# A change to a kernel

A Trainium2 kernel in Tile. Each change is traced through the code before it is run; then its result is given, and at the end why.

## The inputs

From the reference program:

~~~python
kernel_name = 'mk_cond_resid_d4_seqx_r8_717b29'
~~~

The reference program's inputs, by name, type and shape:

~~~text
x: float32 [32, 32, 512]
itok_B_0_15: int32 [32]
itok_B_0_2: int32 [32]
itok_B_3_7: int32 [32]
itok_Bx16_0_63: int32 [32, 16]
itok_B_207_1644: int32 [32]
L0_cond_weights: float32 [16, 32, 32]
L1_cond_W: float32 [512, 512]
L1_cond_lora_A: float32 [5, 512, 32]
L1_cond_lora_B_w: float32 [512, 32]
L2_cond_weight: float32 [8, 512, 512]
L3_cond_Wq: float32 [4096, 512]
L3_cond_Wk: float32 [1024, 512]
L3_cond_Wv: float32 [1024, 512]
L3_cond_Wo: float32 [512, 4096]
L3_cond_q_norm_w: float32 [128]
L3_cond_k_norm_w: float32 [128]
L3_cond_k_cache: float32 [64, 32, 8, 128]
L3_cond_v_cache: float32 [64, 32, 8, 128]
~~~

## The kernel

This version passes the check below. Parts that the changes do not touch are left out, as marked.

~~~python
from contextlib import ExitStack, nullcontext
from types import SimpleNamespace
import numpy as np
import concourse.bass as bass
import concourse.tile as tile
from concourse import mybir
from concourse.bass import ds
from concourse.masks import make_identity
from concourse._compat import with_exitstack
F32 = mybir.dt.float32
I32 = mybir.dt.int32
AF = mybir.ActivationFunctionType
ALU = mybir.AluOpType
AX = mybir.AxisListType
PSUM = bass.MemoryType.PSUM
DRAM = bass.MemoryType.DRAM
P = 128
B, S, HID = 32, 32, 512
D, HQ, HK = 128, 32, 8
REP = HQ // HK
PAGES, PSIZE, NPP = 64, 32, 16
L = NPP * PSIZE
LT = L + S
NT = B * S // P
BT = P // S
KC = HID // P
NS, NL, R = 16, 5, 32
LORA_SCALING = 16 / 32
SCALE = 1.0 / float(np.sqrt(D))
EPS = 1e-6
NCH = (HQ + 2 * HK) // REP
HALF = HQ // 2
NP = NT // 2
KH = KC // 2
QUAD = 4
AHEAD = 8
VS_BUFS = 2
LATE = 12
N_LOW = 9
C_BT, C_SEQ, C_TOK, C_LAB, C_COND = 0, 128, 160, 168, 176
N_INT = 184
PI = 3.1415925
HALF_PI = float(np.float32(np.pi / 2))
INV_2PI = float(np.float32(1.0 / (2.0 * np.pi)))
ROUND = 12582912.0
PI_A = 6.28125
PI_B = float(np.round((2.0 * np.pi - PI_A) * 2.0**20) / 2.0**20)
PI_C = float(2.0 * np.pi - PI_A - PI_B)
@with_exitstack
def cond_resid_kernel(
# ... lines 51 to 57 left out
    lora_a: bass.AP,
    lora_b: bass.AP,
    w_adapt: bass.AP,
    w_qkv: bass.AP,
# ... lines 62 to 67 left out
):
    nc = tc.nc
    H2 = D // 2
    const = ctx.enter_context(tc.tile_pool(name="const", bufs=1))
    dram = ctx.enter_context(tc.tile_pool(name="scratch", bufs=1, space=DRAM))
    q_d = dram.tile([B, D, HQ * S], F32, name="q_d")
    k_d = dram.tile([B, D, HK * S], F32, name="k_d")
    v_d = dram.tile([B * S, HK * D], F32, name="v_d")
    x_d = dram.tile([NT, P, HID], F32, name="x_d")
    o_d = dram.tile([P, HQ, HID], F32, name="o_d")
    r_d = dram.tile([REP, B * S, 2, QUAD], F32, name="r_d")
    pm_i = const.tile([P, 1], I32, name="pm_i")
    nc.gpsimd.iota(pm_i, pattern=[[0, 1]], base=0, channel_multiplier=1)
    pm_m = const.tile([P, 1], I32, name="pm_m")
    nc.vector.tensor_scalar(pm_m, pm_i, S - 1, None, ALU.bitwise_and)
    pm = const.tile([P, 1], F32, name="pm")
    nc.vector.tensor_copy(pm, pm_m)
    first_part = ctx.enter_context(ExitStack())
    xip = first_part.enter_context(tc.tile_pool(name="a_xi", bufs=1, side="right"))
    xs = xip.tile([P, NT, HID], F32, name="xs")
    ii = xip.tile([P, N_INT], I32, name="ii")
    nc.sync.dma_start(out=ii, in_=ints)
    pk = xip.tile([1, B], I32, name="pk")
    def load_x(t: int):
        nc.sync.dma_start(out=xs[:, t, :], in_=x[t * P : (t + 1) * P, :])
    load_x(0)
    nc.sync.dma_start(out=pk, in_=pick[:, :B])
    ident = const.tile([P, P], F32, name="ident")
    make_identity(nc, ident)
    v_idx = const.tile([P, B * L // P], I32, name="v_idx")
    c_idx = xip.tile([P, NT], I32, name="c_idx")
    rows_known = nc.vector.tensor_scalar(
        c_idx, ii[:, C_COND : C_COND + NT], float(S), pm, ALU.mult, ALU.add
    )
    eps_t = const.tile([P, 1], F32, name="eps_t")
    eps_q = const.tile([P, 1], F32, name="eps_q")
    half_pi = const.tile([P, 1], F32, name="half_pi")
    warm = const.tile([P, 1], F32, name="warm")
    key_i = const.tile([P, LT], mybir.dt.int16, name="key_i")
    len_f = const.tile([P, B], F32, name="len_f")
    def constants():
        with tc.issue_after(rows_known.ins):
            constant_values()
    def constant_values():
        nc.vector.tensor_scalar(
            v_idx, ii[:, C_BT : C_BT + B * L // P], float(PSIZE), pm, ALU.mult, ALU.add
        )
        nc.gpsimd.memset(eps_t, EPS)
        nc.gpsimd.memset(eps_q, EPS * D)
        nc.gpsimd.memset(half_pi, HALF_PI)
        nc.gpsimd.iota(
            key_i[:, :L],
            pattern=[[1, L]],
# ... lines 121 to 124 left out
        nc.vector.tensor_copy(len_f, ii[:, C_SEQ : C_SEQ + B])
    picked = []
    def dma_picked(dst: bass.AP, src: bass.AP, number: bass.AP, shape: str):
        with tc.issue_after(picked[-8]) if len(picked) >= 8 else nullcontext():
            row = nc.values_load(
                number,
                engines=(nc.sync.engine,),
                min_val=0,
                max_val=src.shape[0] - 1,
                skip_runtime_bounds_check_because="rows are drawn from the array's own range",
            )
        ins = nc.sync.dma_start(out=dst, in_=src[ds(row, 1)].rearrange(shape))
        picked.append(ins.ins)
    pages_of = {}
    def load_table(b: int):
        pages_of[b] = const.tile([1, NPP], I32, tag="pages", name=f"pages_{b}", bufs=4)
        at = B + b * NPP
        nc.sync.dma_start(out=pages_of[b], in_=pick[:, at : at + NPP])
    class Picked:
        def __init__(self, eng, src: bass.AP, table, dsts, shape: str):
            self.eng, self.src, self.table, self.dsts, self.shape = eng, src, table, dsts, shape
            self.rows = []
            self.name(AHEAD)
        def name(self, count: int):
            n = len(self.rows)
            _, rows = nc.values_load_multi_w_load_instructions(
                self.table[0:1, n : n + count],
                engines=(self.eng.engine,),
                min_val=0,
                max_val=self.src.shape[0] - 1,
                skip_runtime_bounds_check_because="rows are drawn from the array's own range",
            )
            self.rows += rows
        def transfer(self, part):
            for n, out in list(enumerate(self.dsts))[part]:
                row = self.src[ds(self.rows[n], 1)].rearrange(self.shape)
                self.eng.dma_start(out=out, in_=row)
                if n + 1 == len(self.rows) < len(self.dsts):
                    self.name(AHEAD)
    homes, kts, vts, vns, qts, rqs = {}, {}, {}, {}, {}, {}
    def open_home(i: int):
        homes[i] = ctx.enter_context(tc.tile_pool(name=f"home_{i}", bufs=1, side="right"))
    def load_keys(b: int):
        pool = homes[b % 2]
        kt = pool.tile([P, NPP + 1, HK * PSIZE], F32, tag="kt", name=f"kt_{b}")
        kts[b] = kt
    mask = const.tile([P, LT], F32, name="mask")
    def see_keys(b: int):
        nc.vector.tensor_scalar(
            mask, key_i, len_f[:, b : b + 1], 1.0e30, ALU.is_ge, ALU.mult
        )
    def load_new_keys(b: int):
        nc.sync.dma_start(out=kts[b][:, NPP, :], in_=k_d[b])
    def load_queries(b: int, q: int):
        qts[b, q] = qp.tile([P, HALF * S], F32, tag="qt", name=f"qt_{b}_{q}")
        nc.sync.dma_start(
            out=qts[b, q], in_=q_d[b][:, q * HALF * S : (q + 1) * HALF * S]
        )
    def load_inverses(b: int):
        rqs[b] = const.tile([P, 2, QUAD], F32, tag="rq", name=f"rq_{b}", bufs=2)
        nc.sync.dma_start(out=rqs[b], in_=r_d[:, b * S : (b + 1) * S])
    def page_keys(b: int):
        return [kts[b][:, n, :] for n in range(NPP)]
    K_SHAPE = "a d x -> d (a x)"
    named = {}
    def load_page(b: int, n: int):
        if n == 0:
            named[b] = Picked(nc.sync, k_cache, pages_of.pop(b), page_keys(b), K_SHAPE)
        named[b].transfer(slice(n, n + 1))
    def load_value_chunk(b: int, c: int):
        if c == 0:
            vts[b] = homes[b % 2].tile([P, L // P, HK * D], F32, tag="vt", name=f"vt_{b}")
        at = b * (L // P) + c
        nc.gpsimd.indirect_dma_start(
            out=vts[b][:, c, :],
            out_offset=None,
            in_=v_cache,
            in_offset=bass.IndirectOffsetOnAxis(ap=v_idx[:, at : at + 1], axis=0),
        )
    def load_new_values(b: int):
        vn = vnp.tile([P, HK // QUAD, D], F32, tag="vn", name=f"vn_{b}")
        vns[b] = vn
        for u in range(QUAD):
            nc.sync.dma_start(
                out=vn[u * S : (u + 1) * S, :, :],
                in_=v_d[b * S : (b + 1) * S, :].rearrange("s (q u d) -> u s q d", u=QUAD, d=D)[u],
            )
    pa = ctx.enter_context(ExitStack())
    wqps = {}
    xp = pa.enter_context(tc.tile_pool(name="a_x", bufs=1))
    wqps[1] = pa.enter_context(tc.tile_pool(name="a_wq1", bufs=1))
    vsp = pa.enter_context(tc.tile_pool(name="a_vs", bufs=VS_BUFS))
    wqps[0] = wqps[1]
    turn = pa.enter_context(ExitStack())
    wp = turn.enter_context(tc.tile_pool(name="a_w", bufs=1))
    sump = turn.enter_context(tc.tile_pool(name="a_s", bufs=1))
    pairs = {0: turn.enter_context(tc.tile_pool(name="a_pair0", bufs=1))}
    banks = ctx.enter_context(ExitStack())
    ps_m = banks.enter_context(tc.tile_pool(name="a_m", bufs=4, space=PSUM))
    turn_n = banks.enter_context(ExitStack())
    ps_n = turn_n.enter_context(tc.tile_pool(name="a_n", bufs=2, space=PSUM))
    flips = pa.enter_context(ExitStack())
    ps_tr = flips.enter_context(tc.tile_pool(name="a_tr", bufs=2, space=PSUM, side="right"))
    taken = []
    def accumulator(name: str, long: bool = False):
        taken.append(name)
        pool = ps_m if long or len(taken) % 3 else ps_n
        return pool.tile([P, HID], F32, tag="mm", name=name)
    x3_all = xp.tile([P, KC, NT * P], F32, name="x3t")
    def x3t(t: int):
        return x3_all[:, :, t * P : (t + 1) * P]
    cw = wp.tile([P, 2, NT, D], F32, name="cw")
    sw = wp.tile([P, 2, NT, D], F32, name="sw")
    ws = {}
    def load_qkv(c: int, eng=nc.sync):
        ws[c] = wqps[c % 2].tile([P, KC, HID], F32, tag="wq", name=f"wq_{c}")
        eng.dma_start(out=ws[c], in_=w_qkv[c])
    def project_part(ps, c: int, t: int, k: int, cols=slice(0, HID)):
        nc.tensor.matmul(
            ps[:, cols],
            x3t(t)[:, k, :],
            ws[c][:, k, cols],
            start=(k == 0),
            stop=(k == KC - 1),
        )
    def copy_values(ps, c: int, t: int):
        vs = vsp.tile([P, HID], F32, tag="vs", name=f"vs_{c}_{t}")
        nc.scalar.copy(vs, ps)
        return vs
    def store_values(vs, c: int, t: int, eng):
        c0 = (c - (HQ + HK) // REP) * HID
        eng.dma_start(out=v_d[t * P : (t + 1) * P, c0 : c0 + HID], in_=vs)
    def project(c: int, t: int, slots=()):
        ps = accumulator(f"qkv_{c}_{t}", True)
        for k in range(KC):
            project_part(ps, c, t, k)
        for slot in slots:
            flush(slot)
        store_values(copy_values(ps, c, t), c, t, nc.gpsimd)
    PAIRS = [(HQ // REP, HQ // REP + 1)] + [(c, c + 1) for c in range(0, HQ // REP, 2)]
    SET = [0, 1, 0, 1, 0]
    w_of, t_of = {}, {}
    def load_pair(i: int, parts=range(4)):
        if i not in w_of:
            w_of[i] = pairs[SET[i]].tile(
                [P, 2, KC, HID], F32, tag=f"w_{SET[i]}", name=f"w_pair_{i}"
            )
        for part in parts:
            half, n = divmod(part, 2)
            ks = slice(half * KH, (half + 1) * KH)
            nc.sync.dma_start(out=w_of[i][:, n, ks], in_=w_qkv[PAIRS[i][n], :, ks])
    def weight_sum(i: int, n: int, eng, halves=slice(0, KH)):
        w = w_of[i]
        if i not in t_of:
            t_of[i] = turned_pairs[SET[i]].tile(
# ... lines 280 to 290 left out
    x_sums = sump.tile([P, NP, 4, KH, P], F32, name="x_sums")
    def token_sums(p: int):
        a, b = x3t(2 * p), x3t(2 * p + 1)
        s1, s2, s3, s4 = (x_sums[:, p, n] for n in range(4))
        nc.gpsimd.tensor_tensor(s1, b[:, :KH], b[:, KH:], ALU.add)
        nc.gpsimd.tensor_tensor(s2, s1, a[:, :KH], ALU.subtract)
        nc.gpsimd.tensor_tensor(s3, a[:, :KH], b[:, :KH], ALU.subtract)
        nc.gpsimd.tensor_tensor(s4, a[:, KH:], s2, ALU.subtract)
    def product(ps, i: int, p: int, m: int, more: bool = False):
        a, b, w, d = x3t(2 * p), x3t(2 * p + 1), w_of[i], t_of[i]
        of, by = {
# ... lines 302 to 309 left out
        for k in range(KH):
            nc.tensor.matmul(
                ps,
                of[:, k],
                by[:, k],
                start=(not more and k == 0),
                stop=(k == KH - 1),
                skip_group_check=more,
            )
    roots_of = {}
    def unit(n: int, c: int, t: int):
        return SimpleNamespace(n=n, c=c, t=t, q=c < HQ // REP, i=0 if c < HQ // REP else 1)
    def formed(u, a, b, eng):
        u.x = tp.tile([P, REP, D], F32, tag="x", name=f"x_{u.c}_{u.t}", bufs=5)
        eng.tensor_tensor(u.x.rearrange("p h d -> p (h d)"), a, b, ALU.add)
    factors = {}
    def load_factors(n: int, i: int, p: int):
        t = slice(2 * p, 2 * p + 2)
        f = ps_c.tile([P, 2, 2, D], F32, tag="f", name=f"factors_{n}")
        nc.scalar.copy(f[:, 0], cw[:, i, t, :])
        nc.scalar.copy(f[:, 1, :, :H2], sw[:, i, t, :H2])
        factors[n] = f
    def by_cos(u):
        u.a = tp.tile([P, REP, D], F32, tag="ra", name=f"ra_{u.c}_{u.t}", bufs=5)
        w = factors[u.n][:, 0, u.t % 2, :]
        nc.vector.tensor_tensor(
            u.a, u.x, w.unsqueeze(1).to_broadcast([P, REP, D]), ALU.mult
        )
    def by_sin(u, half: int):
        if half == 0:
            u.s = tp.tile([P, REP, D], F32, tag="rs", name=f"rs_{u.c}_{u.t}", bufs=3)
            eng, to, of, w = nc.vector, slice(0, H2), slice(H2, D), factors[u.n][:, 1, u.t % 2, :H2]
        else:
            eng, to, of, w = nc.gpsimd, slice(H2, D), slice(0, H2), sw[:, u.i, u.t, H2:]
        eng.tensor_tensor(
            u.s[:, :, to], u.x[:, :, of], w.unsqueeze(1).to_broadcast([P, REP, H2]), ALU.mult
        )
    def rotated(u):
        nc.gpsimd.tensor_tensor(u.a, u.a, u.s, ALU.add)
    def squares(u, hs=range(REP)):
        if not u.q:
# ... lines 351 to 353 left out
        if (half, u.t) not in roots_of:
            roots_of[half, u.t] = tp.tile(
                [P, REP, QUAD], F32, tag=f"rq_{u.t}", name=f"rq_{half}_{u.t}"
            )
        for h in hs:
            junk = tp.tile([P, D], F32, tag="sq", name=f"sq_{u.c}_{u.t}_{h}", bufs=2)
# ... lines 360 to 363 left out
    def query_roots(half: int, t: int):
        r = roots_of[half, t]
        nc.scalar.activation(r, r, AF.Sqrt, bias=eps_q)
    def query_inverses(half: int, t: int):
        r = roots_of[half, t]
        nc.vector.reciprocal(r, r)
    def store_inverses(half: int, t: int):
        nc.sync.dma_start(
            out=r_d[:, t * P : (t + 1) * P, half, :].rearrange("r x g -> x r g"),
            in_=roots_of.pop((half, t)),
        )
    def key_sums(u):
        u.ss = tp.tile([P, REP], F32, tag="ss", name=f"ss_{u.c}_{u.t}", bufs=4)
        nc.vector.tensor_reduce(u.ss, u.x, AX.X, ALU.add)
    def key_roots(u):
        nc.scalar.activation(u.ss, u.ss, AF.Sqrt, bias=eps_t, scale=1.0 / D)
    def key_inverses(u):
        nc.vector.reciprocal(u.ss, u.ss)
    def key_scales(u, eng):
        if eng is nc.gpsimd:
            eng.tensor_tensor(
                u.a, u.a, u.ss.unsqueeze(2).to_broadcast([P, REP, D]), ALU.mult
            )
            return
        for h in range(REP):
            nc.scalar.activation(
                u.a[:, h, :], u.a[:, h, :], AF.Copy, scale=u.ss[:, h : h + 1]
            )
    turned_heads = {}
    def turn_heads(u):
        key = u.n, u.t
        st = turned_heads.pop(key, None)
        last = st is not None
        if not last:
            st = turned_heads[key] = tp.tile(
# ... lines 399 to 412 left out
        for j in range(BT):
            r = slice(j * S, (j + 1) * S)
            nc.sync.dma_start(
                out=dst[u.t * BT + j, :, x0 : x0 + 2 * REP * S].rearrange(
                    "(k d) x -> d k x", d=S
# ... lines 418 to 421 left out
    BLOCKS = []
    def at(slot: int, do, *args):
        todo.setdefault(slot, []).append((do, args))
    M_ORDER = (1, 5, 2, 6, 3, 7, 4)
    def block(n: int, i: int, p: int):
# ... lines 427 to 432 left out
        def begin(m):
            if m in (2, 4):
                pool = ps_n
            else:
                pool = ps_m
            return pool.tile([P, HID], F32, tag="mm", name=f"m{m}_{i}_{p}")
        def out_of(name, ps, tag, bufs):
            t = rp.tile([P, HID], F32, tag=tag, name=f"{name}_{i}_{p}", bufs=bufs)
            nc.scalar.copy(t, ps)
            setattr(b, name, t)
        def mm(m):
# ... lines 444 to 453 left out
            else:
                product(b.Z if m == 3 else b.X, i, p, m, True)
        V, G = nc.vector, nc.gpsimd
        at(g + 1, lambda: out_of("r1", b.X, "r", 2))
# ... lines 458 to 497 left out
            half, odd = divmod(c1, QUAD)
            if odd == QUAD - 1:
                for t in (2 * p, 2 * p + 1):
                    at(g + 12, query_roots, half, t)
                    at(g + 13, query_inverses, half, t)
                    at(g + 13, store_inverses, half, t)
        else:
            for u, o in ((u11, 5), (u12, 7), (u22, 10), (u21, 11)):
                at(g + o, squares, u)
                at(g + o + 1, key_sums, u)
                at(g + o + 2, key_roots, u)
                at(g + o + 2, key_inverses, u)
                at(g + o + 3, key_scales, u, G if u is u22 else nc.scalar)
                at(g + o + 4, turn_heads, u)
        if n + 1 < len(BLOCKS):
            at(g + 6, load_factors, n + 1, 0 if BLOCKS[n + 1][0] else 1, BLOCKS[n + 1][1])
        return mm
    def flush(slot: int):
        for do, args in todo.pop(slot, ()):
            do(*args)
    with ExitStack() as p1:
        w1p = p1.enter_context(tc.tile_pool(name="a1_w", bufs=1, side="right"))
        wap = p1.enter_context(tc.tile_pool(name="a1_wa", bufs=8, side="right"))
        sp = p1.enter_context(tc.tile_pool(name="a1_t", bufs=2, side="right"))
        wb = w1p.tile([P, KC, HID], F32, name="wb")
        nw = w1p.tile([P, 2, D], F32, name="nw")
        fr = w1p.tile([P, H2], F32, name="fr")
        la = w1p.tile([P, KC, NL * R], F32, name="la")
        lb = w1p.tile([P, HID], F32, name="lb")
        nc.gpsimd.memset(lb, 0.0)
        ones = w1p.tile([P, HID], F32, name="ones")
        nc.vector.memset(ones, 1.0)
        quarter = w1p.tile([P, BT], F32, name="quarter")
        nc.vector.tensor_reduce(
            quarter, ident.rearrange("p (j s) -> p j s", j=BT), AX.X, ALU.add
        )
        mgs, x1ts, lows, x2ts, was = {}, {}, {}, {}, {}
        wide = [w1p.tile([P, P], F32, name=f"low_{i}") for i in range(3)]
        for low in wide:
            nc.gpsimd.memset(low, 0.0)
        def gather_mix(t: int):
            mg = sp.tile([P, S], F32, tag="mg", name=f"mg_{t}", bufs=4)
            nc.gpsimd.indirect_dma_start(
                out=mg,
                out_offset=None,
                in_=w_mix,
                in_offset=bass.IndirectOffsetOnAxis(ap=c_idx[:, t : t + 1], axis=0),
            )
            mgs[t] = mg
        mds = {}
        def mixers(t: int):
            md = sp.tile([P, BT, S], F32, tag="md", name=f"md_{t}", bufs=3)
            nc.vector.tensor_tensor(
                md,
                mgs.pop(t).unsqueeze(1).to_broadcast([P, BT, S]),
                quarter.unsqueeze(2).to_broadcast([P, BT, S]),
                ALU.mult,
            )
            mds[t] = md.rearrange("p j s -> p (j s)")
            nc.vector.tensor_tensor(mds[t], mds[t], ident, ALU.add)
        def mix(t: int):
            md = mds.pop(t)
            px = ps_tr.tile([P, KC, P], F32, tag="tr", name=f"x1t_ps_{t}")
            for k in range(KC):
                nc.tensor.matmul(
                    px[:, k, :], xs[:, t, k * P : (k + 1) * P], md, start=True, stop=True
                )
            x1ts[t] = sp.tile([P, KC, P], F32, tag="x1t", name=f"x1t_{t}", bufs=3)
            nc.scalar.copy(x1ts[t], px)
        def transposed(t: int, dst: bass.AP, name: str):
            pt = ps_tr.tile([P, KC, P], F32, tag="tr", name=f"{name}_ps_{t}")
            for k in range(KC):
                nc.tensor.transpose(pt[:, k, :], xs[:, t, k * P : (k + 1) * P], ident)
            nc.scalar.copy(dst, pt)
        lab = w1p.tile([P, NT], F32, name="lab")
        which = w1p.tile([P, NT, NL], F32, name="which")
        def low_1(t: int):
            plo = ps_m.tile([P, HID], F32, tag="mm", name=f"low_ps_{t}")[:, : NL * R]
            for k in range(KC):
                nc.tensor.matmul(
                    plo, x1ts[t][:, k, :], la[:, k, :], start=(k == 0), stop=(k == KC - 1)
                )
            picked = sp.tile([P, NL, R], F32, tag="picked", name=f"picked_{t}", bufs=1)
            nc.vector.tensor_tensor(
                picked,
                plo.rearrange("p (l r) -> p l r", l=NL),
                which[:, t, :].unsqueeze(2).to_broadcast([P, NL, R]),
                ALU.mult,
            )
            lows[t] = wide[t % 3]
            nc.vector.tensor_reduce(
                lows[t][:, :R], picked.rearrange("p l r -> p r l"), AX.X, ALU.add
            )
        def base(t: int):
            xt = x1ts.pop(t)
            pb = accumulator(f"base_{t}")
            for k in range(KC):
                nc.tensor.matmul(pb, xt[:, k, :], wb[:, k, :], start=(k == 0), stop=False)
                if k == KC - 2:
                    plt = ps_tr.tile([P, P], F32, tag="tr", name=f"lowt_ps_{t}")
                    nc.tensor.transpose(plt, lows.pop(t), ident)
                    lowt = sp.tile([P, P], F32, tag="lowt", name=f"lowt_{t}")
                    nc.scalar.mul(lowt, plt, LORA_SCALING)
            nc.tensor.matmul(pb, lowt, lb, start=False, stop=True)
            nc.vector.tensor_copy(xs[:, t, :], pb)
        def flip_2(t: int):
            x2ts[t] = sp.tile([P, KC, P], F32, tag="x2t", name=f"x2t_{t}")
            transposed(t, x2ts[t], "x2t")
        def load_adapt(b: int):
            was[b] = wap.tile([P, KC, HID], F32, tag="wa", name=f"wa_{b}")
            dma_picked(was[b], w_adapt, pk[0:1, b : b + 1], "a p k o -> p (a k) o")
        def adapt(t: int):
            xt = x2ts.pop(t)
            pa2 = accumulator(f"adapt_{t}")
            for k in range(KC):
                for j in range(BT):
                    r = slice(j * S, (j + 1) * S)
                    nc.tensor.matmul(
                        pa2[r, :],
                        xt[:, k, r],
                        was[t * BT + j][:, k, :],
                        start=(k == 0),
                        stop=(k == KC - 1),
                    )
            nc.vector.tensor_tensor(xs[:, t, :], xs[:, t, :], pa2, ALU.add)
        def angles():
            pos = w1p.tile([P, NT], F32, name="pos")
            with tc.issue_after(rows_known.ins):
                nc.vector.tensor_copy(pos, ii[:, C_TOK : C_TOK + NT])
            nc.vector.tensor_scalar(pos, pos, pm, None, ALU.add)
            ang = w1p.tile([P, NT, H2], F32, name="ang")
            for t in range(NT):
                nc.vector.tensor_scalar(ang[:, t, :], fr, pos[:, t : t + 1], None, ALU.mult)
            af = ang.rearrange("p t f -> p (t f)")
            turns = w1p.tile([P, NT * H2], F32, name="turns")
            nc.vector.tensor_scalar(turns, af, INV_2PI, ROUND, ALU.mult, ALU.add)
            nc.vector.tensor_scalar(turns, turns, -ROUND, None, ALU.add)
            nc.vector.tensor_scalar(nw[:, 0, :], nw[:, 0, :], -1.0, None, ALU.mult)
            for part in (PI_A, PI_B, PI_C):
                nc.vector.scalar_tensor_tensor(af, turns, -part, af, ALU.mult, ALU.add)
            nc.vector.tensor_scalar(af, af, -PI, PI, ALU.max, ALU.min)
            sn = w1p.tile([P, NT, H2], F32, name="sn")
            nc.scalar.activation(sn.rearrange("p t f -> p (t f)"), af, AF.Sin)
            nsn = w1p.tile([P, NT, H2], F32, name="nsn")
            nc.scalar.activation(nsn.rearrange("p t f -> p (t f)"), af, AF.Sin, scale=-1.0)
            nc.vector.scalar_tensor_tensor(turns, af, -1.0, af, ALU.mult, ALU.max)
            cs = w1p.tile([P, NT, H2], F32, name="cs")
            nc.scalar.activation(
                cs.rearrange("p t f -> p (t f)"), turns, AF.Sin, bias=half_pi, scale=-1.0
            )
            for i in range(2):
                w1 = nw[:, i, :H2].unsqueeze(1).to_broadcast([P, NT, H2])
                w2 = nw[:, i, H2:].unsqueeze(1).to_broadcast([P, NT, H2])
                nc.gpsimd.tensor_tensor(cw[:, i, :, :H2], cs, w1, ALU.mult)
                nc.gpsimd.tensor_tensor(cw[:, i, :, H2:], cs, w2, ALU.mult)
                nc.gpsimd.tensor_tensor(sw[:, i, :, :H2], nsn, w2, ALU.mult)
                nc.gpsimd.tensor_tensor(sw[:, i, :, H2:], sn, w1, ALU.mult)
        for t in range(3):
            gather_mix(t)
        load_x(1)
        nc.sync.dma_start(out=la, in_=lora_a)
        nc.scalar.copy(wb[:, 0, 0:1], mgs[0][:, 0:1])
        gate = nc.sync.dma_start(out=wb, in_=w_base)
        loads = ExitStack()
        loads.enter_context(tc.issue_after(gate.ins))
        load_x(2)
        nc.sync.dma_start(out=lb[:R, :], in_=lora_b)
        load_x(3)
        for b in range(BT):
            load_adapt(b)
        nc.sync.dma_start(out=fr, in_=inv_freq)
        nc.sync.dma_start(out=nw, in_=norm_w)
        load_x(4)
        loads.close()
        for b in range(BT, 2 * BT):
            load_adapt(b)
        with tc.issue_after(picked[-1]):
            load_x(5)
            load_x(6)
            load_x(7)
        with tc.issue_after(rows_known.ins):
            nc.vector.tensor_copy(lab, ii[:, C_LAB : C_LAB + NT])
            for l in range(NL):
                nc.vector.tensor_scalar(which[:, :, l], lab, float(l), None, ALU.is_equal)
        with tc.manual_schedule(engines={mybir.EngineType.PE, mybir.EngineType.DVE}):
            idle = ps_tr.tile([P, HID], F32, tag="tr", name="idle_ps")
            for n in (HID, HID, P, P, P, P, P, P):
                nc.tensor.matmul(idle[:, :n], ones[:, :P], ones[:, :n], start=True, stop=True)
            def ahead_of(t: int):
                if t + 3 < NT:
                    gather_mix(t + 3)
                if t < NT:
                    mixers(t)
            def adapt_and_load(t: int):
                adapt(t)
                if t + 2 < NT:
                    for j in range(BT):
                        load_adapt((t + 2) * BT + j)
# ... lines 696 to 699 left out
            ahead_of(2)
            for k in range(KC):
                d = wb[:, k, k * P : (k + 1) * P]
                nc.vector.tensor_tensor(d, d, ident, ALU.add)
            low_1(0)
            low_1(1)
# ... lines 706 to 711 left out
            for n in range(3, NT + 4):
# ... lines 713 to 736 left out
                if n == 4:
                    with tc.issue_after(picked[-1]):
                        load_qkv(NCH - 2)
                if n == 6:
                    with tc.issue_after(picked[-1]):
                        load_pair(0)
    nc.gpsimd.dma_start(out=x_d.rearrange("t p d -> p t d"), in_=xs)
    first_part.close()
    flips.close()
    with_factors = ExitStack()
    ps_c = with_factors.enter_context(
        tc.tile_pool(name="a_c", bufs=2, space=PSUM, side="right")
    )
    turned_pairs = {0: turn.enter_context(tc.tile_pool(name="a_sums0", bufs=1))}
    rp = turn.enter_context(tc.tile_pool(name="a_r", bufs=1))
    tp = turn.enter_context(tc.tile_pool(name="a_t", bufs=1))
    last_pairs = ExitStack()
    pairs[1] = last_pairs.enter_context(tc.tile_pool(name="a_pair1", bufs=1))
    turned_pairs[1] = last_pairs.enter_context(tc.tile_pool(name="a_sums1", bufs=1))
# ... lines 756 to 758 left out
    def wo(h: int):
        return wos[0][:, h, :] if h < HQ - LATE else wos[1][:, h - (HQ - LATE), :]
    def turn_wo(k: int, r: int):
        w = o_d[r * S : (r + 1) * S].rearrange("d (g k) o -> d g k o", k=REP)[:, :, k, :]
        nc.sync.dma_start(out=w, in_=w_o4[r, k])
    def load_wo(h: int):
        i, h0 = (0, h) if h < HQ - LATE else (1, h - (HQ - LATE))
        nc.sync.dma_start(out=wos[i][:, h0 : h0 + 2, :], in_=o_d[:, h : h + 2, :])
    vnp = ctx.enter_context(tc.tile_pool(name="b_vn", bufs=2, side="right"))
    qp = ctx.enter_context(tc.tile_pool(name="b_q", bufs=2, side="right"))
# ... lines 769 to 773 left out
    V, G = nc.vector, nc.gpsimd
# ... lines 775 to 779 left out
    SUMS = ((1, 0, V), (1, 1, V), (2, 0, V), (2, 1, V), (3, 0, G), (3, 1, G), (4, 0, G), (4, 1, G))
# ... lines 781 to 785 left out
    ):
        for slot, (m, h, eng) in zip(slots, SUMS):
            at(slot, weight_sum, i, m, eng, slice(h, h + 1))
    at(7 * 2 + 1, load_qkv, NCH - 1)
    for i in range(REP * REP):
# ... lines 791 to 800 left out
    def open_second_home():
        last_pairs.close()
        open_home(1)
        load_keys(1)
        load_new_keys(1)
        load_table(2)
# ... lines 807 to 841 left out
    ps_s = ctx.enter_context(tc.tile_pool(name="b_s", bufs=1, space=PSUM, side="right"))
    turn_n.close()
    ps_p = ctx.enter_context(tc.tile_pool(name="b_p", bufs=1, space=PSUM, side="right"))
    banks.close()
    wop = ctx.enter_context(tc.tile_pool(name="b_wo", bufs=1, side="right"))
    wos[0] = wop.tile([P, HQ - LATE, HID], F32, name="wo_0")
    ps_o = ctx.enter_context(tc.tile_pool(name="b_o", bufs=1, space=PSUM))
    tp = ctx.enter_context(tc.tile_pool(name="b_t", bufs=2, side="right"))
# ... lines 850 to 852 left out
    def quad_of(b: int, g: int):
        return b, g // QUAD
    seen = const.tile([1, 1], F32, name="seen")
    def see_reduced(low):
        nc.gpsimd.tensor_copy(seen, low[:1, :])
    def scores(b: int, g: int):
        kt, qt = kts[b], qts[quad_of(b, g)]
        kt4 = kt.rearrange("d n (h o) -> d n h o", h=HK)
        ps = ps_s.tile([P, 2 * L], F32, tag="s", name=f"s_ps_{b}_{g}")
        u = g % QUAD
        q = qt[:, u * REP * S : (u + 1) * REP * S]
        nc.tensor.matmul(ps[:, first:L], q, kt4[:, :N_LOW, g, :], start=True, stop=True)
        nc.tensor.matmul(
            ps[:, L : first + LT], q, kt4[:, N_LOW:, g, :], start=True, stop=True
        )
        if u == 0:
            prs[quad_of(b, g)] = tp.tile([P, QUAD, LT], F32, tag="pr", name=f"pr_{b}_{g}")
        pr = prs[quad_of(b, g)][:, u, :]
        low = tp.tile([P, 1], F32, tag="low", name=f"low_{b}_{g}", bufs=4)
        nc.vector.tensor_tensor_reduce(
# ... lines 873 to 876 left out
            3.0e38,
            ALU.add,
            ALU.min,
            low,
        )
        return b, g, pr, low
    def exponentials(b: int, g: int, pr, low):
        quad, u = quad_of(b, g), g % QUAD
        if u == 0:
            dens[quad] = tp.tile([P, QUAD], F32, tag="den", name=f"den_{b}_{g}", bufs=4)
        nc.scalar.activation(
            pr, pr, AF.Exp, bias=low, scale=-1.0, accum_out=dens[quad][:, u : u + 1]
        )
    placed = {}
    def place(b: int, q: int, j: int):
        if j == 0:
            placed[b, q] = tp.tile([P, QUAD, L // P, P], F32, tag="placed", name=f"placed_{b}_{q}")
        pr = prs[b, q][:, :, :L].rearrange("p u (c j s) -> p j u c s", j=P // S, s=S)[:, j]
        part = tp.tile([P, QUAD, L // P, S], F32, tag="turned", name=f"turned_{b}_{q}_{j}")
        nc.vector.transpose(part, pr)
        last = j == QUAD - 1
        if q == 0:
            by = "APPP" if b <= BT and not last else "AAPP"
        elif b <= BT:
            by = "AADD" if b else "AAPP"
        else:
            by = "AAAD" if last else "AADD"
        for i in range(P // S):
# ... lines 905 to 909 left out
            elif by[i] == "P":
                nc.gpsimd.tensor_copy(dst, src)
            else:
                nc.vector.tensor_copy(dst, src)
    pqs, pns = {}, {}
    def gather_new(b: int, q: int):
        pqs[b, q] = tp.tile([P, QUAD, S], F32, tag="pq", name=f"pq_{b}_{q}", bufs=1)
        nc.gpsimd.tensor_copy(pqs[b, q], prs[b, q][:, :, L:])
    def flip_new(b: int, q: int):
        pnp = ps_p.tile([P, P], F32, tag="p", name=f"pn_ps_{b}_{q}")
        nc.tensor.transpose(pnp, pqs.pop((b, q)).rearrange("p u s -> p (u s)"), ident)
        pns[b, q] = tp.tile([P, P], F32, tag="pn", name=f"pn_{b}_{q}")
        nc.scalar.copy(pns[b, q], pnp)
    def values(b: int, g: int):
        vt = vts[b]
        q, u = divmod(g, QUAD)
        if g == 0:
            pos[b] = ps_o.tile([P, QUAD, L], F32, tag="o", name=f"o_ps_{b}")
        po = pos[b][:, u, q * D : (q + 1) * D]
        pt = placed[b, q][:, u, :, :]
        for c in range(L // P):
            nc.tensor.matmul(
                po,
                pt[:, c, :],
                vt[:, c, g * D : (g + 1) * D],
                start=(c == 0 and q == 0),
                stop=(c == L // P - 1 and q == 1),
            )
        if u == QUAD - 1:
            if q == 0:
                new_values(b)
            placed.pop((b, q)), prs.pop((b, q))
            keep(b, q)
    def new_values(b: int):
        vn = vns[b]
        for q in range(HK // QUAD):
            pn = pns.pop((b, q))
            for i in range(QUAD):
                r = slice(i * S, (i + 1) * S)
                nc.tensor.matmul(
                    pos[b][:, i, q * D : (q + 1) * D],
                    pn[r, :],
                    vn[r, q, :],
                    start=(q == 1),
                    stop=(q == 0),
                )
    kept = []
    def keep(b: int, q: int):
        po = pos[b] if q == 0 else pos.pop(b)
        rden = tp.tile([P, QUAD], F32, tag="rden", name=f"rden_{b}_{q}")
        nc.vector.reciprocal(rden, dens.pop((b, q)))
        o = tp.tile([P, QUAD * D], F32, tag="os", name=f"os_{b}_{q}")
        nc.vector.tensor_tensor(
            o.rearrange("p (u d) -> p u d", d=D),
            po[:, :, q * D : (q + 1) * D],
            rden.unsqueeze(2).to_broadcast([P, QUAD, D]),
            ALU.mult,
        )
        at = HK * b + LAG + HK + QUAD - 1 if q == 1 and b < B - 1 else 0
        kept.append((b, q, o, at))
    def flip_kept(n: int):
        while kept and kept[0][3] <= n:
            b, q, o, _ = kept.pop(0)
            t, j = divmod(b, BT)
            if (t, q) not in ots:
                i = (2 * t + q) % 3
                ots[t, q] = places[i].tile(
                    [P, HALF, P], F32, tag=f"ot_{i}", name=f"ot_{t}_{q}", bufs=1
                )
            nc.vector.transpose(
                ots[t, q][:, :, j * S : (j + 1) * S],
                o.rearrange("p (k d) -> p k d", d=S),
            )
    pfs, x3s, added = {}, {}, {}
    def load_residual(t: int):
        x3s[t] = tp.tile([P, HID], F32, tag="os", name=f"x3_{t}")
        nc.sync.dma_start(out=x3s[t], in_=x_d[t])
    def finish(t: int, hs):
        for h in hs:
            if h == 0:
                if t < NT - 1:
                    pfs[t] = ps_p.tile([P, HID], F32, tag="f", name=f"f_ps_{t}")
                else:
                    pfs[t] = ps_s.tile([P, 2 * L], F32, tag="s", name=f"f_ps_{t}")
            nc.tensor.matmul(
                pfs[t][:, :HID],
                ots[t, h // HALF][:, h % HALF, :],
                wo(h),
# ... lines 998 to 1000 left out
            if h == HQ - 1:
                x3 = x3s.pop(t)
                nc.vector.tensor_tensor(x3, x3, pfs.pop(t), ALU.add)
                added[t] = x3
    def finish_by_halves(t: int):
        x3, pf = x3s.pop(t), pfs.pop(t)
        nc.vector.tensor_tensor(x3, x3, pf[:, :HID], ALU.add)
        rest = ps_p.tile([P, HID], F32, tag="f", name="f_ps_last")
        for i, ps in enumerate((rest[:, : HID // 2], pf[:, HID : HID + HID // 2])):
            c = slice(i * HID // 2, (i + 1) * HID // 2)
            for h in range(HALF):
                nc.tensor.matmul(
                    ps, ots[t, 1][:, h, :], wo(HALF + h)[:, c], start=(h == 0), stop=(h == HALF - 1)
                )
            nc.vector.tensor_tensor(x3[:, c], x3[:, c], ps, ALU.add)
            nc.sync.dma_start(out=out[t * P : (t + 1) * P, c], in_=x3[:, c])
    def store_sum(t: int, eng):
        eng.dma_start(out=out[t * P : (t + 1) * P, :], in_=added.pop(t))
    LAG = 8
    SHARE = [1, 1, 2, 1, 1, 1, 1, 1, 2, 1, 1, 1, 1, 1] + [1] * 3 + [0] + [1] * 7 + [0] + [1] * 6
    LAST = SHARE[:14] + [1, 1, 0, 0, 1, 1, 1, 0, 1, 1, 1, 0, 1] + [1, 1, 1, 2, 2]
    BEGIN = BT * HK + LAG - QUAD + 1
    def share(n: int):
        t, i = divmod(n - BEGIN, BT * HK)
        if 0 <= t < NT - 1:
            parts = LAST if t == NT - 2 else SHARE
            done = sum(parts[:i])
            finish(t, range(done, done + parts[i]))
        if i == 0 and 0 < t:
            store_sum(t - 1, nc.scalar)
    units = [(b, g) for b in range(B) for g in range(HK)]
    N = len(units)
    fills = [(t, h, k) for t in range(2, NT) for h in range(2) for k in range(KC)]
    FILLED = 37
    PARTS = [2, 2, 2, 2, 0, 2, 2, 2] + [2, 1, 1, 1, 2, 2, 1, 2]
    PARTS += [2, 1, 1, 0, 2, 1, 0, 2] + [2, 1, 1, 0, 1, 1, 0, 2] + [2, 1, 1, 0, 1]
    filled, unstored = {}, {}
    WO_AT = [*range(7), 14, 22, 30, *range(FILLED + 4, FILLED + 28, 4)]
    def fill(n: int):
        for _ in range(PARTS[n] if n < FILLED else 0):
            t, h, k = fills.pop(0)
            if (h, k) == (0, 0):
                filled[t] = ps_p.tile([P, HID], F32, tag="f", name=f"qkv_{NCH - 1}_{t}")
            project_part(filled[t], NCH - 1, t, k, slice(h * HID // 2, (h + 1) * HID // 2))
            if (h, k) == (1, KC - 1):
                unstored[n + 2] = copy_values(filled.pop(t), NCH - 1, t), NCH - 1, t, nc.sync
    order = {
        mybir.EngineType.PE,
        mybir.EngineType.DVE,
        mybir.EngineType.Activation,
        mybir.EngineType.Pool,
        mybir.EngineType.SP,
    }
    with tc.manual_schedule(engines=order):
        for n in range(N + LAG):
            b, g = divmod(n, HK)
            if n == FILLED + 2:
                pa.close()
                late = ctx.enter_context(tc.tile_pool(name="b_w", bufs=1))
                places.append(late)
                wos[1] = late.tile([P, LATE, HID], F32, name="wo_1")
            if BEGIN <= n <= N and n % (BT * HK) == 0:
                load_residual((n - BEGIN) // (BT * HK))
            if n < N:
                if g == 0 and b >= 1:
                    load_queries(b, 1)
                if g == 0 and 1 <= b < B - 1:
                    load_keys(b + 1)
                    load_new_keys(b + 1)
                    keys.dsts = page_keys(b + 1)
                    keys.transfer(slice(0, 12))
                if g < 3 and b >= 2:
                    load_value_chunk(b, g)
                if g == QUAD and b < B - 1:
                    load_queries(b + 1, 0)
                    load_inverses(b + 1)
                    if b >= 1:
                        keys.transfer(slice(12, NPP))
                    if 1 <= b < B - 2:
                        load_table(b + 2)
                if g == QUAD + 1 and b >= 1:
                    load_new_values(b)
                if g == QUAD + 2 and b < B - 2:
                    keys = Picked(nc.sync, k_cache, pages_of.pop(b + 2), range(NPP), K_SHAPE)
                scored = scores(b, g)
                if g == 2 and b >= 2:
                    see_reduced(scored[-1])
                    load_value_chunk(b, 3)
                exponentials(*scored)
            flip_kept(n)
            anew = n >= LAG and not filled
            if not anew:
                fill(n)
            if n in unstored:
                store_values(*unstored.pop(n))
            if n == QUAD + 1:
                load_new_values(0)
# ... lines 1098 to 1114 left out
            if begins:
                share(n)
            if n < N and g == HK - 1 and b < B - 1:
                see_keys(b + 1)
            if n > N + QUAD:
                at = 4 * (n - N - QUAD - 1)
                finish(NT - 1, range(at, at + 4))
        assert not dens and not prs and not pos and not placed and not pns
        load_residual(NT - 1)
        flip_kept(N + LAG)
        finish(NT - 1, range(3 * QUAD, HALF))
        finish_by_halves(NT - 1)
def _laid_out(i):
    def a(name, *shape):
        v = np.asarray(i[name])
        return v.reshape(shape) if shape else v
    bt = a("itok_Bx16_0_63")
    seq = a("itok_B_207_1644")
    def rows(v):
        return np.repeat(v, S).reshape(NT, P).T
# ... lines 1135 to 1151 left out
    laid = {
# ... lines 1153 to 1155 left out
        "w_mix": a("L0_cond_weights", NS * S, S),
        "w_base": a("L1_cond_W").T.reshape(KC, P, HID).transpose(1, 0, 2),
        "lora_a": a("L1_cond_lora_A", NL, KC, P, R)
        .transpose(2, 1, 0, 3)
        .reshape(P, KC, NL * R),
        "lora_b": a("L1_cond_lora_B_w").T,
        "w_adapt": a("L2_cond_weight")
        .transpose(0, 2, 1)
        .reshape(-1, KC, P, HID)
        .transpose(0, 2, 1, 3),
        "w_qkv": qkv.reshape(NCH, HID, KC, P).transpose(0, 3, 2, 1),
        "w_o": a("L3_cond_Wo").T.reshape(HQ, P, HID).transpose(1, 0, 2),
        "norm_w": np.broadcast_to(
# ... lines 1169 to 1175 left out
def kernel(**inputs):
    import concourse.bacc as bacc
    from concourse.bass_utils import run_bass_kernel_spmd
    nc = bacc.Bacc("TRN2", target_bir_lowering=False, num_devices=1)
    arrays, args = {}, []
    for name, v in _laid_out(inputs).items():
        arrays[f"in_{name}_dram"] = v
        args.append(
            nc.dram_tensor(
# ... lines 1185 to 1187 left out
    args.append(nc.dram_tensor("out_dram", (B * S, HID), F32, kind="ExternalOutput").ap())
# ... lines 1189 to 1193 left out
~~~

## The check

Each version is built for the chip and then run in the instruction-level simulator with its race detector on. The run must end, and the outputs must be finite and agree with the reference within bounds. A version can fail by a data race, a semaphore race, a deadlock, NaN or inf, wrong values, a read of memory that it has not written, or a refusal by the build. The simulator fills memory that was never written with NaN and refuses most reads of bytes that still belong to an earlier tile. Tile gives a tile its slot at its first write; tiles of one tag take their slots in the order in which the code first writes them, while other ready work may be reordered; a deadlock over slots is found when the kernel is built. The race detector takes semaphore waits and drains, with what follows from them, as order. Queue order serves between TensorE's matmuls and transposes, except in the row-tile case below; on another engine it does not order a compute instruction's write after an earlier compute instruction's read, whatever the distance. It also counts as data races, when nothing orders them, two engines on one PSUM bank and 32-partition quadrant, reads included; two matmuls from different row tiles of one tiling mode into one bank and quadrant; and two Pool instructions in which different Q7 cores both read or both write the same 16 partitions, the cores being counted from each operand's start partition. A wait on an engine's compute instruction covers its earlier compute instructions. Most reads of SBUF or PSUM bytes last written under another tensor's name are refused, padding included.

## Change 1, to the kernel above

~~~diff
--- before.py
+++ after.py
@@ -523,8 +523,7 @@
         nw = w1p.tile([P, 2, D], F32, name="nw")
         fr = w1p.tile([P, H2], F32, name="fr")
         la = w1p.tile([P, KC, NL * R], F32, name="la")
-        lb = w1p.tile([P, HID], F32, name="lb")
-        nc.gpsimd.memset(lb, 0.0)
+        lb = w1p.tile([P, P], F32, name="lb")
         ones = w1p.tile([P, HID], F32, name="ones")
         nc.vector.memset(ones, 1.0)
         quarter = w1p.tile([P, BT], F32, name="quarter")
@@ -532,9 +531,6 @@
             quarter, ident.rearrange("p (j s) -> p j s", j=BT), AX.X, ALU.add
         )
         mgs, x1ts, lows, x2ts, was = {}, {}, {}, {}, {}
-        wide = [w1p.tile([P, P], F32, name=f"low_{i}") for i in range(3)]
-        for low in wide:
-            nc.gpsimd.memset(low, 0.0)
         def gather_mix(t: int):
             mg = sp.tile([P, S], F32, tag="mg", name=f"mg_{t}", bufs=4)
             nc.gpsimd.indirect_dma_start(
@@ -584,9 +580,13 @@
                 which[:, t, :].unsqueeze(2).to_broadcast([P, NL, R]),
                 ALU.mult,
             )
-            lows[t] = wide[t % 3]
+            lows[t] = sp.tile([P, KC, R], F32, tag="low", name=f"low_{t}", bufs=3)
+            first_low = lows[t][:, 0, :]
             nc.vector.tensor_reduce(
-                lows[t][:, :R], picked.rearrange("p l r -> p r l"), AX.X, ALU.add
+                first_low, picked.rearrange("p l r -> p r l"), AX.X, ALU.add
+            )
+            nc.vector.tensor_copy(
+                lows[t][:, 1:, :], first_low.unsqueeze(1).to_broadcast([P, KC - 1, R])
             )
         def base(t: int):
             xt = x1ts.pop(t)
@@ -595,10 +595,20 @@
                 nc.tensor.matmul(pb, xt[:, k, :], wb[:, k, :], start=(k == 0), stop=False)
                 if k == KC - 2:
                     plt = ps_tr.tile([P, P], F32, tag="tr", name=f"lowt_ps_{t}")
-                    nc.tensor.transpose(plt, lows.pop(t), ident)
+                    nc.tensor.transpose(
+                        plt, lows.pop(t).rearrange("p j r -> p (j r)"), ident
+                    )
                     lowt = sp.tile([P, P], F32, tag="lowt", name=f"lowt_{t}")
                     nc.scalar.mul(lowt, plt, LORA_SCALING)
-            nc.tensor.matmul(pb, lowt, lb, start=False, stop=True)
+            for j in range(KC):
+                r = slice(j * R, (j + 1) * R)
+                nc.tensor.matmul(
+                    pb[:, j * P : (j + 1) * P],
+                    lowt[r, :],
+                    lb[r, :],
+                    start=False,
+                    stop=(j == KC - 1),
+                )
             nc.vector.tensor_copy(xs[:, t, :], pb)
         def flip_2(t: int):
             x2ts[t] = sp.tile([P, KC, P], F32, tag="x2t", name=f"x2t_{t}")
@@ -661,7 +671,10 @@
         loads = ExitStack()
         loads.enter_context(tc.issue_after(gate.ins))
         load_x(2)
-        nc.sync.dma_start(out=lb[:R, :], in_=lora_b)
+        for j in range(KC):
+            nc.sync.dma_start(
+                out=lb[j * R : (j + 1) * R, :], in_=lora_b[:, j * P : (j + 1) * P]
+            )
         load_x(3)
         for b in range(BT):
             load_adapt(b)
@@ -966,6 +979,8 @@
             ALU.mult,
         )
         at = HK * b + LAG + HK + QUAD - 1 if q == 1 and b < B - 1 else 0
+        if at and b < 3:
+            at += 2
         kept.append((b, q, o, at))
     def flip_kept(n: int):
         while kept and kept[0][3] <= n:
@@ -1032,7 +1047,7 @@
     N = len(units)
     fills = [(t, h, k) for t in range(2, NT) for h in range(2) for k in range(KC)]
     FILLED = 37
-    PARTS = [2, 2, 2, 2, 0, 2, 2, 2] + [2, 1, 1, 1, 2, 2, 1, 2]
+    PARTS = [2, 2, 2, 2, 2, 2, 2, 2] + [0, 1, 1, 1, 2, 2, 1, 2]
     PARTS += [2, 1, 1, 0, 2, 1, 0, 2] + [2, 1, 1, 0, 1, 1, 0, 2] + [2, 1, 1, 0, 1]
     filled, unstored = {}, {}
     WO_AT = [*range(7), 14, 22, 30, *range(FILLED + 4, FILLED + 28, 4)]
~~~

### Trace

1. The diff, hunk by hunk.
- Hunk 1: `lb` in `w1p` shrinks from `[P, HID]` to `[P, P]`; its GpSimd memset goes.
- Hunk 2: the three `wide` tiles and their GpSimd memsets go.
- Hunk 3: `lows[t]` becomes an `sp` tile `[P, KC, R]`, tag `low`, `bufs=3`; the reduce writes block 0, a new `tensor_copy` fills blocks 1 to 3.
- Hunk 4: the transpose into `plt` reads `lows` as `p (j r)`; one matmul into `pb` becomes four, on partition slices `r` of `lowt` and `lb` and column slices of `pb`.
- Hunk 5: one DMA into `lb[:R, :]` becomes four on the sync queue.
- Hunk 6: `at` in `keep` grows by 2 for `q == 1`, `b < 3`.
- Hunk 7: `PARTS[4]` goes 0 to 2, `PARTS[8]` goes 2 to 0.

2. Hunks 1 and 5. Is `lb` read unwritten without its memset? `KC = 4`, `R = 32`. `lora_b` filled `lb[:R, :]` before, so it is `[32, 512]`. The DMAs write partitions 0-31 from columns 0-127 (j=0), 32-63 from 128-255 (j=1), 64-95 from 256-383, and 96-127 from 384-511 (j=3). All 128 × 128 elements are written under the name `lb`, in disjoint partition ranges. Shapes are `[32, 128]` on both sides and the source rows are contiguous runs of 512 bytes. The removed memset took with it only the wait of the `lb` DMA on it.

3. Hunks 2 and 3. Does `lows[t]` keep unwritten bytes? `tensor_reduce` writes `first_low`, 32 columns. `tensor_copy` reads them through `to_broadcast([P, 3, 32])` and writes `lows[t][:, 1:, :]`, columns 32-127. Source and destination do not overlap, both are SBUF fp32 on VectorE and start at partition 0. The copy follows the reduce on the same engine as a read after write on one tile, which Tile tracks from the tile's access history. The transpose in `base` reads 128 columns, all written. The removed memsets were waited on only by the first reduce and transpose of each `wide` tile.

4. Slots of tag `low`. The old code reused `wide[t % 3]`; the new tag has three slots. If `low_1(t + 3)` stood before `base(t)` in the code, the old version would have overwritten an unread tile and given wrong values. So `base(t)` pops `lows[t]` before `low_3` needs the slot of `low_0`, and likewise `low_7` the slot of `low_4`. The calling loop, lines 706 to 736, is left out. The other tag `low`, in `scores`, belongs to the later pool `tp`. Space falls: `lb` saves 1536 bytes per partition, and three tiles of 512 bytes replace three of 512 bytes.

5. Hunk 4, the arithmetic. `plt` holds the transpose, so `lowt[j*32 + r, tok]` is `LORA_SCALING` times `low[tok, r]` for every j. Matmul j contracts 32 partitions: `lowt[r, :]` is `[32, 128]`, `lb[r, :]` is `[32, 128]`, and the output is 128 tokens by columns `j*128` to `j*128+127`. The sum is `low[tok, :]` against `lora_b[:, j*128 + c]`, the same term as before. With `start=False`, each adds onto columns that the four `wb` matmuls wrote after `start=(k == 0)`, so the written-bits are set. Both operands start at the same partition, 0, 32, 64 or 96, as the Trainium skill, "TensorE: Matmul & The Clock Gate", requires of a tile position. The values are right if the four writes do not collide.

6. Hunk 4, the bank. `pb = accumulator(f"base_{t}")` is `pool.tile([P, HID], F32, ...)`: 512 × 4 = 2048 bytes per partition, one bank. By hand:
- j=0: rows 0-31, bytes 0-511 of the bank, partitions 0-127.
- j=1: rows 32-63, bytes 512-1023, partitions 0-127.
- j=2: rows 64-95, bytes 1024-1535, partitions 0-127.
- j=3: rows 96-127, bytes 1536-2047, partitions 0-127.

All four have K = 32 and M = 128, one tiling mode, four different row tiles. Each writes all four quadrants of the same bank. Does anything order them? They stand back to back in the loop with no other instruction between. The inputs `lowt` and `lb` are waited on before the first use, and those waits are on ScalarE and on DMAs, not on an earlier matmul. Tile gives two TensorE instructions queue order only. The Trainium skill, "PSUM — Partial Sum Buffer", states that different row tiles may not reach one bank at the same time, that software must synchronise them, and that two such writes into one bank and quadrant raise the collision error; disjoint columns are not an exemption, since the unit is bank by quadrant. The check counts this pair as a data race. Matmuls j=0 and j=1 of `base(0)` are the first such pair.

7. Does the passing code hold a pattern that contradicts step 6? `new_values` uses row slices `pn[r, :]` and `vn[r, q, :]`, but writes `pos[b][:, i, ...]` of a `[P, QUAD, L]` tile: `L = 512` fp32, so each row tile i has its own bank. `adapt` writes `pa2[r, :]` in one bank, with operands on all 128 partitions and outputs in different quadrants: column tiles. Neither puts two row tiles on one bank and quadrant. The new loop does, on every t from 0 to 7.

8. `stop=(j == KC - 1)` closes the group with the matmul on columns 384-511 only. The same PSUM page says the last flag has no effect on the hardware. Whether the builder objects to the group's shape, the Trainium skill does not say. The reader `tensor_copy(xs[:, t, :], pb)` depends on all four writes.

9. Hunk 6. `at = 8b + 19` becomes 21, 29, 37 for b = 0, 1, 2, instead of 19, 27, 35. `flip_kept` pops in order, so `(b+1, 0)` with `at = 0` waits behind. Tag `os` in `tp` has two slots: `os_{b}_1` and `os_{b+1}_0` are held until step `8b + 21`. The next taker, `os_{b+1}_1`, comes after `values(b+1, 7)`; with a lag of `LAG = 8` that would be step `8b + 23`, still after the flip. The call, in lines 1098 to 1114, is left out. `finish` begins at `BEGIN = 32 + 8 - 4 + 1 = 37` with h = 0, which reads `ots[0, 0]`. At n = 37 `flip_kept(n)` stands before `share(n)` and releases `(2, 1)` and whatever is queued behind it, `(3, 0)` included if kept by then. `load_residual` at n = 64 lies beyond the shifted range.

10. Hunk 7. Old sums: 14 + 12 = 26; new sums: 16 + 10 = 26. The second line gives 9 + 8 + 5 = 22; the total 48 equals `len(fills)`, 6 × 2 × 4. Cumulative new counts: 8 at n=3, 16 at n=7, 16 at n=8, 17 at n=9. Tile t=3 now ends at n=7 instead of n=8, and its store sits at `unstored[9]`; t=2 stores at n=5, so the two `vs` slots suffice. From n=8 on the totals match the old list. `anew = n >= LAG and not filled` is now true at n=8, so `fill(8)` is skipped there, which drops nothing since `PARTS[8]` is 0. The further use of `anew` is left out. The values of t=3 reach `v_d` one step earlier than before, ahead of their readers at b = 12.

11. Weighing. Steps 2 to 5 close on printed lines. Steps 9 and 10 show no fault in what is printed and lie in the last phase of the run; a slot cycle there would stop the build first, but the counts give none. Step 6 holds on every schedule, since no wait lies between the four row-tile matmuls into the single bank of `pb`, and it arises in the first phase at `base(0)`. A refusal by the builder over the flags or the tiling remains possible but rests on nothing printed. The forecast is a data race, reported as a PSUM bank conflict between two matmuls of the new `for j in range(KC)` loop.

Verdict before the run: it fails with a data race (chance of passing: 6 in 100).

### Result

The version failed with a data race.

~~~text
PsumBankConflict: PSUM bank conflict (core 0): PE WRITE(base_0_291) and the earlier PE WRITE(base_0_291) both use PSUM bank 2, partitions 0-31, and nothing orders them: the earlier instruction is PE instruction #30 and engine PE is only synchronized with PE instructions through #28. PSUM collision: two Tensor Engine matmuls from different row tiles (stationary operands at SBUF partitions 0 and 32, tiling mode 32x128) write the same PSUM bank quadrant (partitions 0-127 and 0-127) without ordering. The PE array runs different row tiles of one tiling mode concurrently; on trn2 this is NRT error 1004 (PSUM_COLLISION) at 4 or more fp32 columns per matmul and silently wrong sums at 1-2 columns.
Prior Instruction I-300 :  PE Matmult wait:S[Activation_49]>=4 out=[dt.float32@base_0_291_set:[[512, 128], [1, 128]]] in=[dt.float32@lb_140_set:[[128, 32], [1, 128]], dt.float32@lowt_0_297_set:[[128, 32], [1, 128]]] start_tensor_calc=False stop_tensor_calc=False tile_size=(32, 128) tile_position=(0, 0)  update:S[PE_49]++1
Current Instruction I-301 :  PE Matmult wait:S[DMAHW2_49]>=32 out=[dt.float32@base_0_291_set+128:[[512, 128], [1, 128]]] in=[dt.float32@lb_140_set+4096:[[128, 32], [1, 128]], dt.float32@lowt_0_297_set+4096:[[128, 32], [1, 128]]] start_tensor_calc=False stop_tensor_calc=False tile_size=(32, 128) tile_position=(32, 0)  update:S[PE_49]++1
~~~

## Trying a fix

Step 6 found this fault: I-300 and I-301 are matmuls j=0 and j=1 of `base(0)`, mode 32x128, stationary operands at partitions 0 and 32, both writing `base_0_291` in bank 2 across partitions 0-127. A repair must separate them by quadrant: row tile j takes tokens `r`.

~~~diff
--- before.py
+++ after.py
@@ -524,5 +524,5 @@
         fr = w1p.tile([P, H2], F32, name="fr")
         la = w1p.tile([P, KC, NL * R], F32, name="la")
-        lb = w1p.tile([P, P], F32, name="lb")
+        lb = w1p.tile([P, HID], F32, name="lb")
         ones = w1p.tile([P, HID], F32, name="ones")
         nc.vector.memset(ones, 1.0)
@@ -604,9 +604,9 @@
                 r = slice(j * R, (j + 1) * R)
                 nc.tensor.matmul(
-                    pb[:, j * P : (j + 1) * P],
-                    lowt[r, :],
+                    pb[r, :],
+                    lowt[r, r],
                     lb[r, :],
                     start=False,
-                    stop=(j == KC - 1),
+                    stop=True,
                 )
             nc.vector.tensor_copy(xs[:, t, :], pb)
@@ -674,5 +674,5 @@
         for j in range(KC):
             nc.sync.dma_start(
-                out=lb[j * R : (j + 1) * R, :], in_=lora_b[:, j * P : (j + 1) * P]
+                out=lb[j * R : (j + 1) * R, :], in_=lora_b
             )
         load_x(3)
~~~

Row tile j now writes only partitions 32j to 32j+31, so no two share a bank and quadrant. Each block of `lowt` holds the same 32 ranks, so `lowt[r, r]` against a full copy of `lora_b` gives the same term for those tokens. `lb` returns to its 2048 bytes, which fitted before. The main risk is the accumulation group: it opens over 128 partitions and now closes quadrant by quadrant. A fault in hunks 6 or 7 could also show. Chance of passing: 80 in 100.

The patched version passed the check.

The run confirms that row tiles writing separate quadrants of the bank pass, and that the simulator accepts a group closed by quadrant; it was not run on a chip. The patch cures the fault. Separation by quadrant was not the only repair, as "must separate them by quadrant" has it: a bank for each row tile, or a wait on the earlier matmul, would also keep the writes apart. It gives up the smaller `lb` and the column split, and `lora_b` is now loaded whole four times. `new_values` needs no mending. Hunks 6 and 7 passed together with the rest.

## Why change 1 failed

The deciding rule is in the Trainium skill, "PSUM — Partial Sum Buffer": two matmuls from different row tiles of one tiling mode that write one bank and 32-partition quadrant collide unless software orders them. Before the change, `nc.tensor.matmul(pb, lowt, lb, start=False, stop=True)` was one matmul over all 128 partitions.

A chip would be harmed too: that page reports error 1004 from 4 fp32 columns per matmul, and these write 128 (not run on a chip).

The trace in hindsight. The forecast was right, and step 6 decided it.

Step 11 is false in "no wait lies between the four row-tile matmuls": I-301 carries `wait:S[DMAHW2_49]>=32`. That wait is not on I-300, so the finding stands. Step 11 is also false in "Steps 2 to 5 close on printed lines", since step 4 leans on the left-out lines 706 to 736. Step 2 is too narrow in "only the wait of the `lb` DMA on it": the old matmul read rows 32-127 of `lb` from that memset and so depended on it too. The forecast did not rest on the last two.

Steps 4, 9 and 10 rested on left-out lines, step 9 also on the assumption that `values` runs `LAG = 8` steps behind `scores`. The build accepted the flags and tiling of change 1, closing the builder doubt of step 8 and the slot doubt of step 4. The patched version keeps the `low` tiles, `at += 2` and the new `PARTS`, and its pass settles steps 9 and 10 in the simulator. It showed no second fault.

To carry over. When one matmul is split into matmuls whose operands start at partitions 0, 32, 64 and 96, work out the bank and quadrants that each one writes. Between row tiles of one tiling mode, disjoint columns of one 2 KiB bank still collide unless each row tile has its own bank or its own quadrants, or a wait on the earlier matmul or an explicit drain orders them.
